# A change to a kernel

A Trainium2 kernel in raw Bass. Each change is traced through the code before it is run; then its result is given, and at the end why.

## The inputs

From the reference program:

~~~python
kernel_name = 'mk_hybrid_d1_jaxref_r8_d9f480'
~~~

The reference program's inputs, by name, type and shape:

~~~text
L0_attn_a_x: float32 [1, 2048, 128]
L0_attn_a_W_Q: float32 [128, 128]
L0_attn_a_W_K: float32 [128, 128]
L0_attn_a_W_V: float32 [128, 128]
L0_attn_a_W_O: float32 [128, 128]
L0_attn_b_w_qkv: float32 [384, 128]
L0_attn_b_w_out: float32 [128, 128]
L0_ffn_W_r: float32 [128, 128]
L0_ffn_W_k: float32 [128, 128]
L0_ffn_W_v: float32 [128, 128]
L0_ffn_mu_r: float32 [128]
L0_ffn_mu_k: float32 [128]
~~~

## The kernel

This version passes the check below. Parts that the changes do not touch are left out, as marked.

~~~python
from contextlib import ExitStack
from collections import namedtuple
from itertools import zip_longest
from math import factorial, floor
import numpy as np
import concourse.bass as bass
from concourse import mybir
F32 = mybir.dt.float32
BF16 = mybir.dt.bfloat16
F32R = mybir.dt.float32r
I32 = mybir.dt.int32
ALU = mybir.AluOpType
ACT = mybir.ActivationFunctionType
AX = mybir.AxisListType
P = 128
T = 2048
D = 128
H = 16
HD = D // H
TILES = T // P
CH = 512
NCH = T // CH
TPC = CH // P
G = H // 4
PAIRS = H // 2
EPS = 1e-5
HALVES = 2
PRODUCTS = HALVES * HALVES
POS_ROWS = 4
CONST_ROWS = POS_ROWS + HALVES
STRIDE, PROD_ROW, SHIFT_ROW = 8, 4, 56
SIDE = 64
BOUND = 30.0
SHIFT = -32.0
UNDERFLOW = 104.0
FAR_GROUPS = 2
LOG2_E, LN2_HIGH, LN2_LOW = 1.4426950408889634, 0.693359375, -2.12194440054690583e-4
TO_INTEGER = 1.5 * 2.0 ** 23
LEAST = -87.0
V1 = HD + 1
WARM_UP = 1
KEEP = 4
W_Q, W_K, W_V, W_O, W_R, W_KK, W_VV, W_QKV, W_OUT, MU_R, MU_K = (
    0, 128, 256, 384, 512, 640, 768, 896, 1280, 1408, 1409)
N_W = 1410
W_FIRST = W_O
C_ID, C_SAME, C_TRI, C_BLK, C_HM, C_CQ, C_SQ, C_CK, C_SK = 0, 128, 256, 384, 512, 528, 656, 784, 912
N_C = 1040
C_FIRST = C_BLK
B_ID, B_TRI = 0, 128
N_B = 256
def program(nc, x_in, w_in, c_in, cb_in, krow_in, qrow_in, out):
    with ExitStack() as ctx:
        def sb(name, shape, dt):
            return ctx.enter_context(nc.sbuf_tensor(name, shape, dt))
        def sem(name):
            return ctx.enter_context(nc.semaphore(name))
        ps = ctx.enter_context(nc.psum_tensor("ps", [P, 8, CH], F32))
# ... lines 59 to 81 left out
        negmax = sb("negmax", [P, H * TILES], F32)
        omu = sb("omu", [P, 2], F32)
        rden = sb("rden", [P, TILES * H], F32)
        parts_last = sb("parts_last", [P, 2, HALVES, CH], F32)
        with ExitStack() as rows:
            def row_tensor(name):
                return rows.enter_context(nc.sbuf_tensor(name, [P, PAIRS, CH], F32R))
            qr = [row_tensor(f"qr{n}") for n in range(NCH)]
            kr = [row_tensor(f"kr{n}") for n in range(NCH - 1)]
            with nc.sbuf_tensor("parts_mid", [P, 2, 2, HALVES, CH], F32) as parts_mid:
# ... lines 92 to 95 left out
        scr = sb("scr", [P, 16 * T], F32)
        xt_a = probs[:, 0:T]
        xh_a = probs[:, T:2 * T]
        area = [scr[:, T * i:T * (i + 1)] for i in range(13)]
        (att_t, xh, prev_r, prev_k, mix_rt, mix_k, relu_k, kact, gate_r, spare, xt_b, q_tmp, qft) = area
        k_rot, k_exp, k_relu, k_feat = gate_r, spare, relu_k, kact
        q_rot, q_exp, q_relu, q_feat = prev_r, prev_k, mix_rt, mix_k
        heads_out = mix_k
        k_tmp = att_t
        xt_f = scr[:, 13 * T:14 * T + 1]
        vb = scr[:, 14 * T + 8:14 * T + 8 + TILES * (D + 1)].rearrange("p (t n) -> p t n", t=TILES)
        kvb = scr[:, 15 * T + CH:15 * T + CH + D + H]
        w_mu = scr[:, 15 * T + 2 * CH:15 * T + 2 * CH + 2 * D].rearrange("p (i n) -> p i n", i=2)
        nmt = probs[:, 0:2 * P].rearrange("p (a q) -> p a q", a=2)
        far_x, far_n, far_p, far_probs = (probs[:, 2 * CH * i:2 * CH * (i + 1)].rearrange("p (h q) -> p h q", h=2) for i in range(1, 5))
        far_ot = probs[:, 10 * CH:11 * CH]
        nmp = probs[:, 2 * P:6 * P].rearrange("p (a i q) -> p a i q", a=2, i=HALVES)
        kc = nc.dram_tensor("kc", [NCH, 2, PAIRS, CONST_ROWS, CH], F32, kind="Internal").ap()
        qc = nc.dram_tensor("qc", [NCH, 2, PAIRS, CONST_ROWS, CH], F32, kind="Internal").ap()
        ms = nc.dram_tensor("ms", [2, P, HALVES, P], F32, kind="Internal").ap()
        def sems(names):
            return [sem(s) for s in names.split()]
        x_loaded = [sem(f"x_loaded{n}") for n in range(NCH)]
        x_again = [sem(f"x_again{n}") for n in range(NCH)]
        rows_loaded = [[[sem(f"{m}_rows_loaded{n}_{side}") for side in range(2)] for m in "qk"] for n in range(NCH)]
# ... lines 121 to 123 left out
        w_loaded, w_rest, c_loaded, c_rest, cb_loaded, stored = sems("w_loaded w_rest c_loaded c_rest cb_loaded stored")
        ln1_ready = [sem(f"ln1_ready{n}") for n in range(NCH)]
        pool_ready, dve_step = sems("pool_ready dve_step")
        ln_var, ln_rstd, ln_shift, xh_ready, xt_psum, xt_ready = (
            [sem(f"{s}{i}") for i in range(4)] for s in ("ln_var", "ln_rstd", "ln_shift", "xh_ready", "xt_psum", "xt_ready"))
# ... lines 129 to 135 left out
        s_done, exp_done, mask_done, pv_done, ot_ready, o_recip, o_norm = sems(
            "s_done exp_done mask_done pv_done ot_ready o_recip o_norm")
        att_ready, y_psum, y_added = sems("att_ready y_psum y_added")
        mu_ready, shifted, mixed, fk_psum, fr_psum, relu_ready, gate_ready, kact_ready, fv_psum, f_added = sems(
            "mu_ready shifted mixed fk_psum fr_psum relu_ready gate_ready kact_ready fv_psum f_added")
# ... lines 141 to 143 left out
        ident = cs[:, C_ID:C_ID + P]
        block = ctx.enter_context(nc.Block())
        def live(c, pair, kb):
            reach = floor((2 * BOUND + UNDERFLOW) * 2.0 ** (pair + 1)) + 1
            return max(0, P * kb - CH * c), min(CH, P * (kb + 1) - 1 + reach - CH * c)
        def pair_blocks(c, pair):
            diagonal = [(TPC * c + j, *live(c, pair, TPC * c + j)) for j in range(TPC)]
            diagonal[0] = (TPC * c, 0, CH)
            full = [(kb, *live(c, pair, kb)) for kb in range(TPC * c) if live(c, pair, kb)[1] > 0]
            if not full:
                return diagonal
            mixed_in = min(TPC - 1, len(full))
            order = [b for pair_of in zip(diagonal, full[:mixed_in]) for b in pair_of]
            return order + diagonal[mixed_in:] + full[mixed_in:]
        def far_blocks(c, pair):
            near = {kb: w1 for kb, _, w1 in pair_blocks(c, pair)}
            return [(kb, near.get(kb, 0)) for kb in range(TPC * (c + 1)) if near.get(kb, 0) < CH]
        Unit = namedtuple("Unit", "c g i lane n last blocks masked step masks")
        ORDER = ((1, 1), (1, 2), (1, 3), (0, 0), (0, 1), (0, 2), (0, 3), (1, 0), (2, 1), (2, 2), (2, 3), (2, 0), (3, 1), (3, 2), (3, 0), (3, 3))
        def units_of(group, lane):
            c, g = group
            both = list(zip_longest(*(pair_blocks(c, 2 * g + u) for u in range(2))))
            return [(c, g, i, lane, i == len(both) - 1, blocks) for i, blocks in enumerate(both)]
        plan = []
# ... lines 168 to 174 left out
        ends = [unit for unit in plan if unit.last]
        place = {(unit.c, unit.g): k for k, unit in enumerate(ends)}
        TURN, SCALE = 1, 2
        assert all(b.n - a.n >= SCALE for a, b in zip(ends, ends[1:]))
        STEPS = plan[-1].step + sum(b is not None for b in plan[-1].blocks)
        def step_of(unit, u):
            return unit.step + (u if unit.blocks[0] else 0)
        def steps_with(unit):
            return unit.step + sum(b is not None for b in unit.blocks)
        def probs_slot(unit):
            i = unit.n
            if i % 4 == 1:
                return x[:, :, :].rearrange("p t d -> p (t d)").rearrange("p (h q) -> p h q", h=4)
            k = (0, 0, 1, 2)[i % 4]
            return probs[:, k * 4 * CH:(k + 1) * 4 * CH].rearrange("p (h q) -> p h q", h=4)
        def at_least(eng, s, count):
            if count > 0:
                eng.wait_ge(s, count)
        def cols(n):
            return slice(CH * n, CH * (n + 1))
        def tiles(n):
            return slice(TPC * n, TPC * (n + 1))
        def ln_apply(engine, waits, l, n, dst):
            waits.wait_ge(ln_rstd[l], n + 1)
            for j in range(TPC):
                ins = engine.tensor_scalar(dst[:, P * j:P * (j + 1)], x[:, TPC * n + j, :], negmean[:, n, j:j + 1],
                                           rstd[:, n, j:j + 1], ALU.add, ALU.mult)
            ins.then_inc(xh_ready[l] if l != LN1 else ln1_ready[n], 1)
        def each(*stages):
            for stage in stages:
                for n in range(NCH):
                    stage(n)
        def in_turn(*stages):
            for n in range(NCH + len(stages) - 1):
                for i, stage in enumerate(stages):
                    if stage and 0 <= n - i < NCH:
                        stage(n - i)
        def but_first(stage):
            return lambda n: stage(n) if n else None
        def trail(first, second):
            for n in range(NCH + 1):
                if n < NCH:
                    first(n)
                if n:
                    second(n - 1)
        def low(n):
            return n
        def high(n):
            return 4 + n
        LN1, LN2, LN3, LN4 = range(4)
        ROW_LOADS = 16 * PRODUCTS
        CONST_LOADS = 16 * 2 * 2
        ZEROED = {(1, 1): 1, (0, 0): 2, (2, 1): 3, (2, 0): 4, (3, 0): 5, (3, 1): 6}
        @block.sync
        def _(sp):
            xd = x_in.rearrange("(t p) d -> p t d", p=P)
            def load_x(n):
                sp.dma_start(x[:, tiles(n), :], xd[:, tiles(n), :]).then_inc(x_loaded[n], 16)
            def wait_zeroed(n, m, sides):
                if (n, m) == (0, 1):
                    sp.wait_ge(first_zeroed, 1)
                elif (n, m) == (1, 0):
                    for side in sides:
                        sp.wait_ge(*((first_zeroed, 2), (half_zeroed, 1))[side])
                else:
                    sp.wait_ge(zeroed, ZEROED[n, m])
# ... lines 241 to 258 left out
            def copy_constants(i, a, b, m):
                dst, src = ((qc, qrow_in), (kc, krow_in))[m]
                sp.dma_start(dst[a:b].rearrange("n s j r t -> (n s j) (r t)"),
                             src[a:b].rearrange("n j t -> (n j) t")).then_inc(const_copied[i], 16)
            FIRST = ((0, 1), (1, 0), (1, 1))
# ... lines 264 to 288 left out
            for m in range(2):
                constant_rows(NCH - 1, m)
                for side in range(2):
                    product_rows(NCH - 1, m, side)
            sp.wait_ge(flag_ready, 1)
            small = sp.value_load(flag[0:1, 0:1], min_val=0, max_val=1)
            with sp.If(small == 0):
                for n in range(NCH):
                    sp.wait_ge(const_loaded[n][0], CONST_LOADS)
                sp.wait_ge(g_parts, 2)
                sp.dma_start(ms.rearrange("a p i q -> p a (i q)"), nmp.rearrange("p a i q -> p a (i q)")).then_inc(g_stored, 16)
                sp.wait_ge(g_stored, 16)
                for s in range(2):
                    a = SIDE * s + SHIFT_ROW
                    for n in range(NCH):
                        sp.dma_start(qr[n][a:a + HALVES, :, :].bitcast(F32).rearrange("i j (b q) -> i (j b) q", q=P),
                                     ms[s, 32 * n:32 * (n + 1)].rearrange("p i q -> i p q")).then_inc(g_rows, 16)
            sp.wait_ge(pv_done, 4 + 1 + max(unit.n for unit in plan if unit.n % 4 == 1))
            for n in range(NCH):
                sp.dma_start(x[:, tiles(n), :], xd[:, tiles(n), :]).then_inc(x_again[n], 16)
            od = out.rearrange("(t p) d -> p t d", p=P)
            for n in range(NCH):
                sp.wait_ge(f_added, NCH + n + 1)
                sp.dma_start(od[:, tiles(n), :], x[:, tiles(n), :]).then_inc(stored, 16)
            sp.wait_ge(stored, 16 * NCH)
        @block.gpsimd
        def _(pool):
            nc.gpsimd.memset(neghalf[:], -0.5).then_inc(pool_ready, 1)
            nc.gpsimd.memset(kr[1].bitcast(F32)[:, :, :], 0.0).then_inc(zeroed, 1)
            pool.wait_ge(pool_ready, 1)
            def rstd_of(l, n):
                pool.wait_ge(ln_var[l], n + 1)
                nc.gpsimd.tensor_tensor(rstd[:, n], veps[:, n], neghalf[:], ALU.pow).then_inc(ln_rstd[l], 1)
            def shift_of(l, n):
                rstd_of(l, n)
                pool.wait_ge(ln_rstd[l], n + 1)
                nc.gpsimd.tensor_tensor(shift_by[:, n], negmean[:, n], rstd[:, n], ALU.mult).then_inc(ln_shift[l], 1)
            def shift(f, n):
                pool.wait_ge(xt_ready[(LN2, LN4)[f]], n + 1)
                nc.gpsimd.tensor_scalar(prev_r[:, cols(n)], xt_f[:, cols(n)], omu[:, 0:1], 0.0, ALU.mult, ALU.add).then_inc(shifted, 1)
            def turned_qk(n):
                for s, (a, b) in enumerate(((q_rot, q_tmp), (k_rot, k_tmp))):
                    pool.wait_ge((rot_parts_q, rot_parts_k)[s], n + 1)
                    nc.gpsimd.tensor_tensor(a[:, cols(n)], a[:, cols(n)], b[:, cols(n)], ALU.add).then_inc(rot_ready, 1)
            for n in range(NCH):
                rstd_of(LN1, n)
# ... lines 335 to 340 left out
            for n in range(1, NCH - 1):
                for m in range(2):
                    for side in range(2):
                        pool.wait_ge(rows_loaded[n][m][side], ROW_LOADS)
            nc.gpsimd.memset(kr[3].bitcast(F32)[:, :, :], 0.0).then_inc(zeroed, 1)
            each(lambda n: shift_of(LN2, n), lambda n: shift(0, n))
            each(lambda n: shift_of(LN3, n))
            for n in range(NCH - 1):
                turned_qk(n)
            each(lambda n: shift_of(LN4, n), lambda n: shift(1, n))
        @block.scalar
        def _(act):
            act.wait_ge(pool_ready, 1)
            nc.scalar.activation(warm[:, 0:1], neghalf[:, 0:1], ACT.Exp).then_inc(exp_done, 3)
            for z, pairs in ((kr[0], PAIRS), (qr[1], PAIRS // 2)):
                nc.scalar.activation(z[:, 0:pairs, :].rearrange("p j t -> p (j t)"),
                                     neghalf[:, 0:1].broadcast_to([P, pairs * CH]), ACT.Copy, scale=0.0).then_inc(first_zeroed, 1)
            def turned(psum, ready, n, bank, dst):
                act.wait_ge(psum, n + 1)
                nc.scalar.copy(dst, ps[:, bank, :]).then_inc(ready, 1)
            def take_high(n, s):
                act.wait_ge(qk_psum, 2 * n + s + 1)
                nc.scalar.activation(parts[n][s][0].bitcast(F32R), ps[:, 4 + 2 * s + n % 2, :], ACT.Copy,
                                     scale=(float(HD) ** -0.5, 1.0)[s]).then_inc(hi_ready, 1)
            def take_xt(n):
                turned(xt_psum[LN1], xt_ready[LN1], n, 0, xt_a[:, cols(n)])
            def take_values(n):
                act.wait_ge(v_psum, n + 1)
                act.wait_ge(vaug_ready, 1)
                nc.scalar.copy(vaug[:, tiles(n), 0:H * V1].rearrange("p t (h v) -> p t h v", h=H)[:, :, :, 0:HD],
                               ps[:, 2 + n % 2, :].rearrange("p (t h v) -> p t h v", t=TPC, h=H)).then_inc(v_ready[n % 2], 1)
# ... lines 372 to 382 left out
            def exps(unit):
                slot = probs_slot(unit)
                act.wait_ge(pv_done, unit.n + 1)
                for u, block in enumerate(unit.blocks):
                    if block:
                        _, w0, w1 = block
                        n = step_of(unit, u)
                        act.wait_ge(s_done, n + 1)
                        b = 2 * (n % 3)
                        nc.scalar.activation(slot[:, 2 * u:2 * u + 2, w0:w1], ps[:, b:b + 2, w0:w1], ACT.Exp).then_inc(exp_done, 1)
            for unit in plan:
                exps(unit)
            def ln_act(l, n):
                act.wait_ge(ln_shift[l], n + 1)
                for j in range(TPC):
                    t = TPC * n + j
                    ins = nc.scalar.activation(xh[:, P * t:P * (t + 1)], x[:, t, :], ACT.Identity,
                                               bias=shift_by[:, n, j:j + 1], scale=rstd[:, n, j:j + 1])
                ins.then_inc(xh_ready[l], 1)
            def load_table(f):
                nc.scalar.activation(warm[:, 0:1], neghalf[:, 0:1], f)
            def relu(f, n):
                act.wait_ge(fk_psum, NCH * f + n + 1)
                nc.scalar.activation(relu_k[:, cols(n)], ps[:, high(n), :], ACT.Relu).then_inc(relu_ready, 1)
            def gate(f, n):
                act.wait_ge(fr_psum, NCH * f + n + 1)
                nc.scalar.activation(gate_r[:, cols(n)], ps[:, low(n), :], ACT.Sigmoid).then_inc(gate_ready, 1)
            def take_v(n):
                act.wait_ge(bv_psum, n + 1)
                nc.scalar.copy(vb[:, tiles(n), 0:D], ps[:, high(n), :].rearrange("p (t d) -> p t d", t=TPC)).then_inc(bv_ready, 1)
            def feature_parts(s, n):
                src, e, r = ((q_rot, q_exp, q_relu), (k_rot, k_exp, k_relu))[s]
                act.wait_ge(*((rot_ready, 2 * n + s + 1) if n < NCH - 1 else (rot_last, s + 1)))
                nc.scalar.activation(e[:, cols(n)], src[:, cols(n)], ACT.Exp).then_inc(feat_act, 1)
                nc.scalar.activation(r[:, cols(n)], src[:, cols(n)], ACT.Relu).then_inc(feat_act, 1)
            def turned_f(f, n):
                l = (LN2, LN4)[f]
                turned(xt_psum[l], xt_ready[l], n, low(n), xt_f[:, 1 + CH * n:1 + CH * (n + 1)])
            def last_gate(n):
                gate(0, n)
                if n == NCH - 1:
                    load_table(ACT.Exp)
            load_table(ACT.Sigmoid)
            ln_act(LN2, 0)
            turned_f(0, 0)
            in_turn(but_first(lambda n: ln_act(LN2, n)), but_first(lambda n: turned_f(0, n)), lambda n: relu(0, n), last_gate, None,
                    lambda n: ln_act(LN3, n),
                    lambda n: turned(xt_psum[LN3], xt_ready[LN3], n, low(n), xt_b[:, cols(n)]))
            trail(lambda n: [feature_parts(s, n) for s in range(2)], take_v)
            each(lambda n: turned(qft_psum, qft_ready, n, low(n), qft[:, cols(n)]),
                 lambda n: turned(nt_psum, nt_ready, n, low(n), att_t[:, cols(n)]))
# ... lines 434 to 436 left out
        def _(dve):
            steps = [0]
            def then(ins):
                steps[0] += 1
                ins.then_inc(dve_step, 1)
                dve.wait_ge(dve_step, steps[0])
            def ln_stats(l, n):
                for j in range(TPC):
                    steps[0] += 1
                    nc.vector.bn_stats(stats[:, n, j, :], x[:, TPC * n + j, :]).then_inc(dve_step, 1)
                for j in range(TPC):
                    dve.wait_ge(dve_step, steps[0] - TPC + 1 + j)
                    ins = nc.vector.bn_aggr(mv[:, n, j, :], stats[:, n, j, :])
                then(ins)
                nc.vector.tensor_scalar(negmean[:, n], mv[:, n, :, 0], -1.0, None, ALU.mult)
                nc.vector.tensor_scalar(veps[:, n], mv[:, n, :, 1], EPS, None, ALU.add).then_inc(ln_var[l], 1)
            def ln1_stats(n):
                dve.wait_ge(x_loaded[n], 16)
                ln_stats(LN1, n)
            def ln1_apply(n):
                if n % 2 == 0:
                    ln_apply(nc.vector, dve, LN1, n, xh_a[:, cols(n)])
            def low_half(n, s):
                dve.wait_ge(hi_ready, 2 * n + s + 1)
                nc.vector.scalar_tensor_tensor(parts[n][s][1], ps[:, 4 + 2 * s + n % 2, :], (float(HD) ** -0.5, 1.0)[s],
                                               parts[n][s][0], ALU.mult, ALU.subtract).then_inc(parts_ready, 1)
            def take_values(n):
                dve.wait_ge(v_psum, n + 1)
                nc.vector.tensor_copy(vaug[:, tiles(n), 0:H * V1].rearrange("p t (h v) -> p t h v", h=H)[:, :, :, 0:HD],
                                      ps[:, 2 + n % 2, :].rearrange("p (t h v) -> p t h v", t=TPC, h=H)).then_inc(v_ready[n % 2], 1)
# ... lines 467 to 522 left out
                def go(ins):
                    g_steps[0] += 1
                    ins.then_inc(g_step, 1)
                    dve.wait_ge(g_step, g_steps[0])
# ... lines 527 to 552 left out
            def turn_sums(k):
                dve.wait_ge(pv_done, 4 + ends[k].n + 1)
                at_least(dve, o_norm, k)
                nc.vector.transpose(ot[:], ps[:, 6 + ends[k].lane, :]).then_inc(ot_ready, 1)
            def scale(k):
                c, g = ends[k].c, ends[k].g
                for m in range(2):
                    if k == (place[0, 0], 0)[m]:
                        for side in range(2):
                            dve.wait_ge(rows_loaded[0][m][side], ROW_LOADS)
                dve.wait_ge(ot_ready, k + 1)
                sums = ot[:, :].rearrange("p (b r) -> p b r", r=32)
                if c > 0 and g < FAR_GROUPS:
                    then(nc.vector.tensor_tensor(summed[:], sums[:, :, 0:V1], far[:, FAR_GROUPS * (c - 1) + g], ALU.add))
                    sums = summed
                nc.vector.reciprocal(o_inv[:], sums[:, :, HD]).then_inc(o_recip, 1)
                dve.wait_ge(o_recip, k + 1)
                nc.vector.tensor_tensor(att[:, cols(c)].rearrange("p (b r) -> p b r", r=32)[:, :, HD * g:HD * (g + 1)], sums[:, :, 0:HD],
                                        o_inv[:].unsqueeze(2).broadcast_to([P, 4 * TPC, HD]), ALU.mult).then_inc(o_norm, 1)
                if k == max(place[c, i] for i in range(G)):
                    dve.wait_ge(o_norm, k + 1)
                    nc.vector.transpose(att_t[:, cols(c)], att[:, cols(c)]).then_inc(att_ready, 1)
            def follow(unit):
                if unit.masked:
                    w0 = unit.blocks[0][1]
                    slot = probs_slot(unit)[:, :, w0:w0 + P]
                    dve.wait_ge(exp_done, 3 + steps_with(unit))
                    nc.vector.tensor_tensor(slot, slot, cs[:, C_TRI:C_TRI + P].unsqueeze(1).broadcast_to([P, 4, P]),
                                            ALU.min).then_inc(mask_done, 1)
                for k, end in enumerate(ends):
                    if unit.n == end.n + TURN:
                        turn_sums(k)
                    if unit.n == end.n + SCALE:
                        scale(k)
            for unit in plan:
                follow(unit)
            turn_sums(len(ends) - 1)
            scale(len(ends) - 1)
            dve.wait_ge(c_rest, 16)
            dve.wait_ge(w_rest, 16)
            nc.vector.tensor_scalar(omu[:, :], w[:, MU_R:MU_K + 1], -1.0, 1.0, ALU.mult, ALU.add).then_inc(dve_step, 1)
            steps[0] += 1
            dve.wait_ge(dve_step, steps[0])
            nc.vector.memset(vb[:, :, D:D + 1], 1.0)
            nc.vector.memset(xt_f[:, 0:1], 0.0)
            nc.vector.tensor_scalar(w_mu[:, 0], w[:, W_KK:W_KK + D], w[:, MU_K:MU_K + 1], None, ALU.mult)
            nc.vector.tensor_scalar(w_mu[:, 1], w[:, W_KK:W_KK + D], omu[:, 1:2], None, ALU.mult).then_inc(mu_ready, 1)
            def add_y(n):
                dve.wait_ge(x_again[n], 16)
                dve.wait_ge(y_psum, n + 1)
                nc.vector.tensor_tensor(x[:, tiles(n), :], ps[:, high(n), :].rearrange("p (t d) -> p t d", t=TPC), x[:, tiles(n), :],
                                        ALU.add).then_inc(y_added, 1)
                dve.wait_ge(y_added, n + 1)
                ln_stats(LN2, n)
            def mix_r(f, n):
                dve.wait_ge(shifted, NCH * f + n + 1)
                nc.vector.scalar_tensor_tensor(mix_rt[:, cols(n)], xt_f[:, 1 + CH * n:1 + CH * (n + 1)], w[:, MU_R:MU_R + 1],
                                               prev_r[:, cols(n)], ALU.mult, ALU.add).then_inc(mixed, 1)
            def k_squared(f, n):
                dve.wait_ge(relu_ready, NCH * f + n + 1)
                nc.vector.scalar_tensor_tensor(kact[:, cols(n)], ps[:, high(n), :], 0.0, relu_k[:, cols(n)],
                                               ALU.max, ALU.mult).then_inc(kact_ready, 1)
            def add_mix(f, n, l):
                dve.wait_ge(gate_ready, NCH * f + n + 1)
                dve.wait_ge(fv_psum, NCH * f + n + 1)
                then(nc.vector.tensor_tensor(gate_r[:, cols(n)], ps[:, high(n), :], gate_r[:, cols(n)], ALU.mult))
                nc.vector.tensor_tensor(x[:, tiles(n), :], x[:, tiles(n), :], gate_r[:, cols(n)].rearrange("p (t d) -> p t d", t=TPC),
                                        ALU.add).then_inc(f_added, 1)
                if l is not None:
                    dve.wait_ge(f_added, NCH * f + n + 1)
                    ln_stats(l, n)
            def rope(s, n):
                rot, tmp_all, bank, c_cos, c_sin = ((q_rot, q_tmp, high(n), C_CQ, C_SQ), (k_rot, k_tmp, low(n), C_CK, C_SK))[s]
                dve.wait_ge((bq_psum, bk_psum)[s], n + 1)
                a = ps[:, bank, :].rearrange("p (t h e) -> p t h e", t=TPC, h=H)
                cos, sin = (cs[:, c0 + HD * TPC * n:c0 + HD * TPC * (n + 1)].rearrange("p (t e) -> p t e", t=TPC).unsqueeze(2)
                            for c0 in (c_cos, c_sin))
                r, tmp = (z[:, cols(n)].rearrange("p (t h e) -> p t h e", t=TPC, h=H) for z in (rot, tmp_all))
                e = HD // 2
                nc.vector.tensor_tensor(r, a, cos.broadcast_to([P, TPC, H, HD]), ALU.mult)
                nc.vector.tensor_tensor(tmp[:, :, :, 0:e], a[:, :, :, e:], sin[:, :, :, 0:e].broadcast_to([P, TPC, H, e]), ALU.mult)
                nc.vector.tensor_tensor(tmp[:, :, :, e:], a[:, :, :, 0:e], sin[:, :, :, e:].broadcast_to([P, TPC, H, e]),
                                        ALU.mult).then_inc((rot_parts_q, rot_parts_k)[s], 1)
                if n == NCH - 1:
                    dve.wait_ge((rot_parts_q, rot_parts_k)[s], NCH)
                    nc.vector.tensor_tensor(rot[:, cols(n)], rot[:, cols(n)], tmp_all[:, cols(n)], ALU.add).then_inc(rot_last, 1)
            def features(n):
                for s, (e, r, feat) in enumerate(((q_exp, q_relu, q_feat), (k_exp, k_relu, k_feat))):
                    dve.wait_ge(feat_act, 4 * n + 2 * s + 2)
                    nc.vector.scalar_tensor_tensor(feat[:, cols(n)], e[:, cols(n)], 1.0, r[:, cols(n)],
                                                   ALU.min, ALU.add).then_inc(feat_ready, 1)
            each(add_y)
            trail(lambda n: (mix_r(0, n), k_squared(0, n)), lambda n: add_mix(0, n, LN3))
            for n in range(NCH + 2):
                if n < NCH:
                    rope(0, n)
                    rope(1, n)
# ... lines 650 to 652 left out
            nc.vector.tensor_tensor(kvb[:, 0:D], ps[:, high(0), 0:D], cs[:, C_BLK:C_BLK + D], ALU.mult)
            nc.vector.tensor_scalar(kvb[:, D:D + H], cs[:, C_HM:C_HM + H], ps[:, high(0), D:D + 1], None, ALU.mult).then_inc(kv_ready, 1)
            def divide(n):
                dve.wait_ge(n_psum, n + 1)
# ... lines 657 to 663 left out
            def add_y2(n):
                dve.wait_ge(y2_psum, n + 1)
                nc.vector.tensor_tensor(x[:, tiles(n), :], ps[:, high(n), :].rearrange("p (t d) -> p t d", t=TPC), x[:, tiles(n), :],
                                        ALU.add).then_inc(y2_added, 1)
                dve.wait_ge(y2_added, n + 1)
                ln_stats(LN4, n)
# ... lines 670 to 673 left out
        def _(pe):
            def turn(src, bank, done):
                for j in range(TPC):
                    ins = nc.tensor.transpose(ps[:, bank, P * j:P * (j + 1)], src[:, P * j:P * (j + 1)], ident)
                ins.then_inc(done, 1)
            def natural(bank, src, c0):
                for j in range(TPC):
                    ins = nc.tensor.matmul(ps[:, bank, P * j:P * (j + 1)], src[:, P * j:P * (j + 1)], w[:, c0:c0 + D],
                                           start=True, stop=True)
                return ins
            def turn_ln1(n):
                pe.wait_ge(ln1_ready[n], 1)
                at_least(pe, xt_ready[LN1], n)
                turn(xh_a[:, cols(n)], 0, xt_psum[LN1])
            def query_or_key(n, s):
                pe.wait_ge(xt_ready[LN1], n + 1)
                if n >= 2:
                    pe.wait_ge(parts_ready, 2 * (n - 2) + s + 1)
                nc.tensor.matmul(ps[:, 4 + 2 * s + n % 2, :], w[:, (W_Q, W_K)[s]:(W_Q, W_K)[s] + D], xt_a[:, cols(n)],
                                 start=True, stop=True).then_inc(qk_psum, 1)
            def values(n):
                at_least(pe, v_ready[n % 2], n // 2)
                natural(2 + n % 2, xt_a[:, cols(n)], W_V).then_inc(v_psum, 1)
            def gram_products():
                for i, c0 in enumerate((W_Q, W_K)):
                    ins = nc.tensor.matmul(ps[:, 1, P * i:P * (i + 1)], w[:, c0:c0 + D], w[:, c0:c0 + D], start=True, stop=True)
                ins.then_inc(gram_psum, 1)
            def fourth_powers():
                pe.wait_ge(gram_ready, 1)
                for i in range(2):
                    ins = nc.tensor.matmul(ps[:, 1, P * i:P * (i + 1)], gram[:, i, :], gram[:, 1 - i, :], start=True, stop=True)
                ins.then_inc(turns_psum, 1)
            def sum_of_heads():
                pe.wait_ge(fourth_ready, 1)
                nc.tensor.matmul(ps[0:1, 1, 0:P], fourth[:, :], cs[:, C_SAME:C_SAME + P], start=True, stop=True).then_inc(bound_psum, 1)
# ... lines 709 to 714 left out
            def wait_rows(n, m, side):
                if (n, m, side) not in rows_seen:
                    rows_seen.add((n, m, side))
                    pe.wait_ge(const_loaded[n][m], CONST_LOADS)
                    pe.wait_ge(rows_loaded[n][m][side], ROW_LOADS)
            def keep_clock(count, bank):
                for _ in range(count):
                    nc.tensor.matmul(ps[:, bank, 0:2 * P], cb[:, B_ID:B_ID + P], cb[:, 0:2 * P], start=True, stop=True)
            def turn_ahead(n):
                if n + 1 < NCH:
                    turn_ln1(n + 1)
# ... lines 726 to 797 left out
            def score(unit, u):
                if unit is None or unit.blocks[u] is None:
                    return
                kb, w0, w1 = unit.blocks[u]
                n = step_of(unit, u)
                wait_rows(unit.c, 0, unit.g // 2)
                wait_rows(kb // TPC, 1, unit.g // 2)
                pe.wait_ge(exp_done, n + 1)
                for v in range(2):
                    a, j = SIDE * v, 2 * unit.g + u
                    ins = nc.tensor.matmul(ps[:, 2 * (n % 3) + v, w0:w1],
                                           kr[kb // TPC][a:a + SIDE, j, P * (kb % TPC):P * (kb % TPC + 1)],
                                           qr[unit.c][a:a + SIDE, j, w0:w1], start=True, stop=True)
                ins.then_inc(s_done, 1)
            def weigh(unit):
                if unit.i == 0:
                    ended = [place[e.c, e.g] for e in ends if e.lane == unit.lane and e.n < unit.n]
                    if ended:
                        pe.wait_ge(ot_ready, 1 + max(ended))
                pe.wait_ge(exp_done, 3 + steps_with(unit))
                if unit.masked:
                    pe.wait_ge(mask_done, unit.masks + 1)
                for v in range(4):
                    if unit.blocks[v // 2]:
                        kb, w0, w1 = unit.blocks[v // 2]
                        h = 4 * unit.g + v
                        ins = nc.tensor.matmul(ps[32 * v:32 * v + V1, 6 + unit.lane, w0:w1], vaug[:, kb, V1 * h:V1 * (h + 1)],
                                               probs_slot(unit)[:, v, w0:w1],
                                               start=(unit.i == 0), stop=unit.last, skip_group_check=True)
                ins.then_inc(pv_done, 1)
            pe.wait_ge(v_ready[0], NCH // 2)
            pe.wait_ge(v_ready[1], NCH // 2)
            pe.wait_ge(parts_ready, 2 * NCH)
            nc.tensor.matmul(ps[:, 6, 0:2 * P], cb[:, B_ID:B_ID + P], cb[:, 0:2 * P], start=True, stop=True).then_inc(branched, 1)
            keep_clock(KEEP, 6)
            for unit in plan[:2]:
# ... lines 834 to 837 left out
                if unit.n:
                    weigh(plan[unit.n - 1])
                score(ahead, 1)
            weigh(plan[-1])
            def stage(ready, free):
                for s, count in (ready, free):
                    at_least(pe, s, count)
            def project(n):
                stage((att_ready, n + 1), (ot_ready, G * NCH) if n == 3 else (exp_done, 3 + STEPS))
                natural(high(n), att_t[:, cols(n)], W_O).then_inc(y_psum, 1)
            def turn_ln2(n):
                stage((xh_ready[LN2], n + 1), (exp_done, 3 + STEPS))
                turn(xh[:, cols(n)], low(n), xt_psum[LN2])
            def mix_k_in(f, n):
                stage((xt_ready[(LN2, LN4)[f]], n + 1), ((y_added, y2_added)[f], n + 1))
                pe.wait_ge(mu_ready, 1)
                for i in range(2):
                    ins = nc.tensor.matmul(ps[:, high(n), :], w_mu[:, i], xt_f[:, CH * n + 1 - i:CH * (n + 1) + 1 - i],
                                           start=(i == 0), stop=(i == 1))
                ins.then_inc(fk_psum, 1)
            def mix_r_in(f, n):
                stage((mixed, NCH * f + n + 1), (xt_ready[(LN2, LN4)[f]], n + 1))
                ins = natural(low(n), mix_rt[:, cols(n)], W_R)
                ins.then_inc(fr_psum, 1)
            def mix_out(f, n):
                stage((kact_ready, NCH * f + n + 1), (kact_ready, NCH * f + n + 1))
                natural(high(n), kact[:, cols(n)], W_VV).then_inc(fv_psum, 1)
            def turn_ln3(n):
                stage((xh_ready[LN3], n + 1), (gate_ready, n + 1))
                turn(xh[:, cols(n)], low(n), xt_psum[LN3])
            def q_b(n):
                stage((xt_ready[LN3], n + 1), (f_added, n + 1))
                natural(high(n), xt_b[:, cols(n)], W_QKV).then_inc(bq_psum, 1)
            def k_b(n):
                stage((xt_ready[LN3], n + 1), (xt_ready[LN3], n + 1))
                natural(low(n), xt_b[:, cols(n)], W_QKV + D).then_inc(bk_psum, 1)
            def v_b(n):
                stage((xt_ready[LN3], n + 1), (rot_parts_q, n + 1))
                natural(high(n), xt_b[:, cols(n)], W_QKV + 2 * D).then_inc(bv_psum, 1)
            def turn_q(n):
                stage((feat_ready, 2 * n + 1), (rot_parts_k, n + 1))
                turn(q_feat[:, cols(n)], low(n), qft_psum)
            def summarize(n):
                stage((feat_ready, 2 * n + 2), (bv_ready, n + 1))
                for j in range(TPC):
                    t = TPC * n + j
                    ins = nc.tensor.matmul(ps[:, high(0), 0:D + 1], k_feat[:, P * t:P * (t + 1)], vb[:, t, :],
                                           start=(t == 0), stop=(t == TILES - 1))
                if n == NCH - 1:
                    ins.then_inc(kv_psum, 1)
            def numerators(n):
                stage((kv_ready, 1), (qft_ready, NCH))
                for j in range(TPC):
                    t = TPC * n + j
                    ins = nc.tensor.matmul(ps[:, t // 2, t % 2 * (CH // 2):t % 2 * (CH // 2) + D + H], qft[:, P * t:P * (t + 1)],
                                           kvb[:, 0:D + H], start=True, stop=True)
                ins.then_inc(n_psum, 1)
            def turn_heads(n):
                stage((n_ready, n + 1), (n_ready, n // 2 + 1))
                turn(heads_out[:, cols(n)], low(n), nt_psum)
            def project_b(n):
                stage((nt_ready, n + 1), (n_ready, high(n) // 2 + 1))
                natural(high(n), att_t[:, cols(n)], W_OUT).then_inc(y2_psum, 1)
            def turn_ln4(n):
                stage((xh_ready[LN4], n + 1), (nt_ready, n + 1))
                turn(xh[:, cols(n)], low(n), xt_psum[LN4])
            pe.wait_ge(w_rest, 16)
            for n in range(NCH - 1):
                project(n)
            project(NCH - 1)
            turn_ln2(0)
            mix_k_in(0, 0)
            def mix_rv(f, n):
                mix_r_in(f, n)
                mix_out(f, n)
            in_turn(but_first(turn_ln2), but_first(lambda n: mix_k_in(0, n)), lambda n: mix_rv(0, n), None, None, turn_ln3, lambda n: (q_b(n), k_b(n)))
            each(v_b, lambda n: (turn_q(n), summarize(n)),
                 numerators)
            for n in range(NCH - 1):
# ... lines 917 to 928 left out
    def high(a):
        return (np.ascontiguousarray(a, f).view(np.uint32) & np.uint32(0xFFFFF000)).view(f)
    def bits(a):
        return (np.ascontiguousarray(a, f).view(np.uint32) >> np.uint32(16)).astype(np.uint16)
# ... lines 933 to 957 left out
def kernel(L0_attn_a_x, L0_attn_a_W_Q, L0_attn_a_W_K, L0_attn_a_W_V, L0_attn_a_W_O, L0_attn_b_w_qkv, L0_attn_b_w_out,
# ... lines 959 to 974 left out
    args = [nc.dram_tensor(name, a.shape, mybir.dt.from_np(a.dtype), kind="ExternalInput").ap() for name, a in arrays.items()]
    out = nc.dram_tensor("out_y", (T, D), F32, kind="ExternalOutput").ap()
# ... lines 977 to 980 left out
~~~

## The check

Each version is built for the chip and then run in the instruction-level simulator with its race detector on. The run must end, and the outputs must be finite and agree with the reference within bounds. A version can fail by a data race, a semaphore race, a deadlock, NaN or inf, wrong values, a read of memory that it has not written, or a refusal by the build. The simulator fills memory that was never written with NaN and refuses most reads of bytes that still belong to an earlier tile. The race detector takes semaphore waits and drains, with what follows from them, as order. Queue order serves between TensorE's matmuls and transposes, except in the row-tile case below; on another engine it does not order a compute instruction's write after an earlier compute instruction's read, whatever the distance. It also counts as data races, when nothing orders them, two engines on one PSUM bank and 32-partition quadrant, reads included; two matmuls from different row tiles of one tiling mode into one bank and quadrant; and two Pool instructions in which different Q7 cores both read or both write the same 16 partitions, the cores being counted from each operand's start partition. A wait on an engine's compute instruction covers its earlier compute instructions. Most reads of SBUF or PSUM bytes last written under another tensor's name are refused, padding included.

## Change 1, to the kernel above

~~~diff
--- before.py
+++ after.py
@@ -96,16 +96,16 @@
         scr = sb("scr", [P, 16 * T], F32)
         xt_a = probs[:, 0:T]
         xh_a = probs[:, T:2 * T]
-        area = [scr[:, T * i:T * (i + 1)] for i in range(13)]
-        (att_t, xh, prev_r, prev_k, mix_rt, mix_k, relu_k, kact, gate_r, spare, xt_b, q_tmp, qft) = area
+        xt_f = scr[:, 2 * T:3 * T + 1]
+        area = [scr[:, T * i:T * (i + 1)] for i in range(2)] + [scr[:, T * i + 8:T * (i + 1) + 8] for i in range(3, 14)]
+        (att_t, xh, prev_r, mix_rt, mix_k, relu_k, kact, gate_r, spare, xt_b, q_tmp, qft, prev_k) = area
         k_rot, k_exp, k_relu, k_feat = gate_r, spare, relu_k, kact
         q_rot, q_exp, q_relu, q_feat = prev_r, prev_k, mix_rt, mix_k
         heads_out = mix_k
         k_tmp = att_t
-        xt_f = scr[:, 13 * T:14 * T + 1]
         vb = scr[:, 14 * T + 8:14 * T + 8 + TILES * (D + 1)].rearrange("p (t n) -> p t n", t=TILES)
         kvb = scr[:, 15 * T + CH:15 * T + CH + D + H]
-        w_mu = scr[:, 15 * T + 2 * CH:15 * T + 2 * CH + 2 * D].rearrange("p (i n) -> p i n", i=2)
+        w_mu = negmax[:, :].rearrange("p (i n) -> p i n", i=2)
         nmt = probs[:, 0:2 * P].rearrange("p (a q) -> p a q", a=2)
         far_x, far_n, far_p, far_probs = (probs[:, 2 * CH * i:2 * CH * (i + 1)].rearrange("p (h q) -> p h q", h=2) for i in range(1, 5))
         far_ot = probs[:, 10 * CH:11 * CH]
@@ -175,16 +175,25 @@
         ends = [unit for unit in plan if unit.last]
         place = {(unit.c, unit.g): k for k, unit in enumerate(ends)}
         TURN, SCALE = 1, 2
+        X_BACK = 8
+        TILE_AT, TAKEN_AT = (2, 4, 6, 8), 9
+        ASIDE = {9: (0, 0), 10: (0, 1), 12: (0, 2), 13: (1, 0), 14: (1, 1), 15: (1, 2)}
+        ASIDES = 3
+        assert all(ends[k].i >= TAKEN_AT for k in ASIDE)
         assert all(b.n - a.n >= SCALE for a, b in zip(ends, ends[1:]))
         STEPS = plan[-1].step + sum(b is not None for b in plan[-1].blocks)
         def step_of(unit, u):
             return unit.step + (u if unit.blocks[0] else 0)
         def steps_with(unit):
             return unit.step + sum(b is not None for b in unit.blocks)
+        def in_x(unit):
+            return unit.n % 4 == 1 and place[unit.c, unit.g] < X_BACK
         def probs_slot(unit):
             i = unit.n
+            if in_x(unit):
+                return x[:, :, :].rearrange("p t d -> p (t d)").rearrange("p (h q) -> p h q", h=4)
             if i % 4 == 1:
-                return x[:, :, :].rearrange("p t d -> p (t d)").rearrange("p (h q) -> p h q", h=4)
+                return parts_last[:, :, :, :].rearrange("p m i q -> p (m i) q")
             k = (0, 0, 1, 2)[i % 4]
             return probs[:, k * 4 * CH:(k + 1) * 4 * CH].rearrange("p (h q) -> p h q", h=4)
         def at_least(eng, s, count):
@@ -303,7 +312,7 @@
                     for n in range(NCH):
                         sp.dma_start(qr[n][a:a + HALVES, :, :].bitcast(F32).rearrange("i j (b q) -> i (j b) q", q=P),
                                      ms[s, 32 * n:32 * (n + 1)].rearrange("p i q -> i p q")).then_inc(g_rows, 16)
-            sp.wait_ge(pv_done, 4 + 1 + max(unit.n for unit in plan if unit.n % 4 == 1))
+            sp.wait_ge(pv_done, 4 + 1 + max(unit.n for unit in plan if in_x(unit)))
             for n in range(NCH):
                 sp.dma_start(x[:, tiles(n), :], xd[:, tiles(n), :]).then_inc(x_again[n], 16)
             od = out.rearrange("(t p) d -> p t d", p=P)
@@ -343,7 +352,10 @@
                     for side in range(2):
                         pool.wait_ge(rows_loaded[n][m][side], ROW_LOADS)
             nc.gpsimd.memset(kr[3].bitcast(F32)[:, :, :], 0.0).then_inc(zeroed, 1)
-            each(lambda n: shift_of(LN2, n), lambda n: shift(0, n))
+            for n in range(ASIDES):
+                rstd_of(LN2, n)
+            shift_of(LN2, NCH - 1)
+            shift(0, NCH - 1)
             each(lambda n: shift_of(LN3, n))
             for n in range(NCH - 1):
                 turned_qk(n)
@@ -383,6 +395,10 @@
             def exps(unit):
                 slot = probs_slot(unit)
                 act.wait_ge(pv_done, unit.n + 1)
+                if unit.n == min(other.n for other in plan if other.n % 4 == 1 and not in_x(other)):
+                    for m in range(2):
+                        for side in range(2):
+                            act.wait_ge(rows_loaded[NCH - 1][m][side], ROW_LOADS)
                 for u, block in enumerate(unit.blocks):
                     if block:
                         _, w0, w1 = block
@@ -418,16 +434,27 @@
             def turned_f(f, n):
                 l = (LN2, LN4)[f]
                 turned(xt_psum[l], xt_ready[l], n, low(n), xt_f[:, 1 + CH * n:1 + CH * (n + 1)])
-            def last_gate(n):
-                gate(0, n)
-                if n == NCH - 1:
-                    load_table(ACT.Exp)
+            def turned_b(n):
+                turned(xt_psum[LN3], xt_ready[LN3], n, low(n), xt_b[:, cols(n)])
             load_table(ACT.Sigmoid)
-            ln_act(LN2, 0)
-            turned_f(0, 0)
-            in_turn(but_first(lambda n: ln_act(LN2, n)), but_first(lambda n: turned_f(0, n)), lambda n: relu(0, n), last_gate, None,
-                    lambda n: ln_act(LN3, n),
-                    lambda n: turned(xt_psum[LN3], xt_ready[LN3], n, low(n), xt_b[:, cols(n)]))
+            for n in range(ASIDES):
+                relu(0, n)
+            gate(0, 0)
+            gate(0, 1)
+            ln_act(LN2, 3)
+            gate(0, 2)
+            turned_f(0, 3)
+            ln_act(LN3, 0)
+            relu(0, 3)
+            turned_b(0)
+            ln_act(LN3, 1)
+            turned_b(1)
+            gate(0, 3)
+            load_table(ACT.Exp)
+            ln_act(LN3, 2)
+            turned_b(2)
+            ln_act(LN3, 3)
+            turned_b(3)
             trail(lambda n: [feature_parts(s, n) for s in range(2)], take_v)
             each(lambda n: turned(qft_psum, qft_ready, n, low(n), qft[:, cols(n)]),
                  lambda n: turned(nt_psum, nt_ready, n, low(n), att_t[:, cols(n)]))
@@ -572,6 +599,40 @@
                 if k == max(place[c, i] for i in range(G)):
                     dve.wait_ge(o_norm, k + 1)
                     nc.vector.transpose(att_t[:, cols(c)], att[:, cols(c)]).then_inc(att_ready, 1)
+            def add_y(n, bank):
+                dve.wait_ge(x_again[n], 16)
+                dve.wait_ge(y_psum, n + 1)
+                nc.vector.tensor_tensor(x[:, tiles(n), :], ps[:, bank, :].rearrange("p (t d) -> p t d", t=TPC), x[:, tiles(n), :],
+                                        ALU.add).then_inc(y_added, 1)
+                dve.wait_ge(y_added, n + 1)
+                ln_stats(LN2, n)
+            def mixes(n, bank):
+                dve.wait_ge(xt_psum[LN2], n + 1)
+                nc.vector.tensor_copy(xt_f[:, 1 + CH * n:1 + CH * (n + 1)], ps[:, bank, :]).then_inc(xt_ready[LN2], 1)
+                dve.wait_ge(xt_ready[LN2], n + 1)
+                now, last = xt_f[:, 1 + CH * n:1 + CH * (n + 1)], xt_f[:, cols(n)]
+                nc.vector.tensor_scalar(prev_r[:, cols(n)], last, omu[:, 0:1], None, ALU.mult)
+                then(nc.vector.tensor_scalar(mix_k[:, cols(n)], last, omu[:, 1:2], None, ALU.mult))
+                then(nc.vector.scalar_tensor_tensor(mix_k[:, cols(n)], now, w[:, MU_K:MU_K + 1], mix_k[:, cols(n)], ALU.mult, ALU.add))
+                nc.vector.scalar_tensor_tensor(mix_rt[:, cols(n)], now, w[:, MU_R:MU_R + 1], prev_r[:, cols(n)],
+                                               ALU.mult, ALU.add).then_inc(mixed, 1)
+            def weights_of_mixes():
+                dve.wait_ge(c_rest, 16)
+                dve.wait_ge(w_rest, 16)
+                then(nc.vector.tensor_scalar(omu[:, :], w[:, MU_R:MU_K + 1], -1.0, 1.0, ALU.mult, ALU.add))
+                nc.vector.memset(xt_f[:, 0:1], 0.0)
+                nc.vector.tensor_scalar(w_mu[:, 0], w[:, W_KK:W_KK + D], w[:, MU_K:MU_K + 1], None, ALU.mult)
+                nc.vector.tensor_scalar(w_mu[:, 1], w[:, W_KK:W_KK + D], omu[:, 1:2], None, ALU.mult).then_inc(mu_ready, 1)
+            def aside(k):
+                turn, n = ASIDE[k]
+                bank = 6 + 1 - ends[k].lane
+                if turn:
+                    mixes(n, bank)
+                else:
+                    if n == 0:
+                        weights_of_mixes()
+                    add_y(n, bank)
+                    ln_apply(nc.vector, dve, LN2, n, xh[:, cols(n)])
             def follow(unit):
                 if unit.masked:
                     w0 = unit.blocks[0][1]
@@ -584,28 +645,15 @@
                         turn_sums(k)
                     if unit.n == end.n + SCALE:
                         scale(k)
+                if place[unit.c, unit.g] in ASIDE and unit.i == TAKEN_AT:
+                    aside(place[unit.c, unit.g])
             for unit in plan:
                 follow(unit)
             turn_sums(len(ends) - 1)
             scale(len(ends) - 1)
-            dve.wait_ge(c_rest, 16)
-            dve.wait_ge(w_rest, 16)
-            nc.vector.tensor_scalar(omu[:, :], w[:, MU_R:MU_K + 1], -1.0, 1.0, ALU.mult, ALU.add).then_inc(dve_step, 1)
-            steps[0] += 1
-            dve.wait_ge(dve_step, steps[0])
             nc.vector.memset(vb[:, :, D:D + 1], 1.0)
-            nc.vector.memset(xt_f[:, 0:1], 0.0)
-            nc.vector.tensor_scalar(w_mu[:, 0], w[:, W_KK:W_KK + D], w[:, MU_K:MU_K + 1], None, ALU.mult)
-            nc.vector.tensor_scalar(w_mu[:, 1], w[:, W_KK:W_KK + D], omu[:, 1:2], None, ALU.mult).then_inc(mu_ready, 1)
-            def add_y(n):
-                dve.wait_ge(x_again[n], 16)
-                dve.wait_ge(y_psum, n + 1)
-                nc.vector.tensor_tensor(x[:, tiles(n), :], ps[:, high(n), :].rearrange("p (t d) -> p t d", t=TPC), x[:, tiles(n), :],
-                                        ALU.add).then_inc(y_added, 1)
-                dve.wait_ge(y_added, n + 1)
-                ln_stats(LN2, n)
             def mix_r(f, n):
-                dve.wait_ge(shifted, NCH * f + n + 1)
+                dve.wait_ge(shifted, f + (n + 1 if f else 1))
                 nc.vector.scalar_tensor_tensor(mix_rt[:, cols(n)], xt_f[:, 1 + CH * n:1 + CH * (n + 1)], w[:, MU_R:MU_R + 1],
                                                prev_r[:, cols(n)], ALU.mult, ALU.add).then_inc(mixed, 1)
             def k_squared(f, n):
@@ -641,9 +689,17 @@
                     dve.wait_ge(feat_act, 4 * n + 2 * s + 2)
                     nc.vector.scalar_tensor_tensor(feat[:, cols(n)], e[:, cols(n)], 1.0, r[:, cols(n)],
                                                    ALU.min, ALU.add).then_inc(feat_ready, 1)
-            each(add_y)
-            trail(lambda n: (mix_r(0, n), k_squared(0, n)), lambda n: add_mix(0, n, LN3))
-            for n in range(NCH + 2):
+            for n in range(ASIDES):
+                k_squared(0, n)
+            add_y(3, high(3))
+            for n in range(ASIDES):
+                add_mix(0, n, LN3)
+            mix_r(0, 3)
+            k_squared(0, 3)
+            rope(0, 0)
+            rope(1, 0)
+            add_mix(0, 3, LN3)
+            for n in range(1, NCH + 2):
                 if n < NCH:
                     rope(0, n)
                     rope(1, n)
@@ -814,6 +870,9 @@
                     ended = [place[e.c, e.g] for e in ends if e.lane == unit.lane and e.n < unit.n]
                     if ended:
                         pe.wait_ge(ot_ready, 1 + max(ended))
+                    if place[unit.c, unit.g] - 1 in ASIDE:
+                        turn, n = ASIDE[place[unit.c, unit.g] - 1]
+                        pe.wait_ge((y_added, xt_ready[LN2])[turn], n + 1)
                 pe.wait_ge(exp_done, 3 + steps_with(unit))
                 if unit.masked:
                     pe.wait_ge(mask_done, unit.masks + 1)
@@ -825,6 +884,24 @@
                                                probs_slot(unit)[:, v, w0:w1],
                                                start=(unit.i == 0), stop=unit.last, skip_group_check=True)
                 ins.then_inc(pv_done, 1)
+            def aside(unit):
+                k = place[unit.c, unit.g]
+                if k not in ASIDE or unit.i not in TILE_AT:
+                    return
+                turn, n = ASIDE[k]
+                j = TILE_AT.index(unit.i)
+                if j == 0:
+                    pe.wait_ge(ot_ready, k)
+                    pe.wait_ge(*((att_ready, n + 1), (xh_ready[LN2], n + 1))[turn])
+                    pe.wait_ge(w_rest, 16)
+                tile = ps[:, 6 + 1 - unit.lane, P * j:P * (j + 1)]
+                src = slice(CH * n + P * j, CH * n + P * (j + 1))
+                if turn:
+                    ins = nc.tensor.transpose(tile, xh[:, src], ident)
+                else:
+                    ins = nc.tensor.matmul(tile, att_t[:, src], w[:, W_O:W_O + D], start=True, stop=True)
+                if j == TPC - 1:
+                    ins.then_inc((y_psum, xt_psum[LN2])[turn], 1)
             pe.wait_ge(v_ready[0], NCH // 2)
             pe.wait_ge(v_ready[1], NCH // 2)
             pe.wait_ge(parts_ready, 2 * NCH)
@@ -838,6 +915,7 @@
                 if unit.n:
                     weigh(plan[unit.n - 1])
                 score(ahead, 1)
+                aside(unit)
             weigh(plan[-1])
             def stage(ready, free):
                 for s, count in (ready, free):
@@ -850,6 +928,10 @@
                 turn(xh[:, cols(n)], low(n), xt_psum[LN2])
             def mix_k_in(f, n):
                 stage((xt_ready[(LN2, LN4)[f]], n + 1), ((y_added, y2_added)[f], n + 1))
+                if f == 0 and n < ASIDES:
+                    stage((mixed, n + 1), (exp_done, 3 + STEPS))
+                    nc.tensor.matmul(ps[:, high(n), :], w[:, W_KK:W_KK + D], mix_k[:, cols(n)], start=True, stop=True).then_inc(fk_psum, 1)
+                    return
                 pe.wait_ge(mu_ready, 1)
                 for i in range(2):
                     ins = nc.tensor.matmul(ps[:, high(n), :], w_mu[:, i], xt_f[:, CH * n + 1 - i:CH * (n + 1) + 1 - i],
@@ -901,16 +983,25 @@
             def turn_ln4(n):
                 stage((xh_ready[LN4], n + 1), (nt_ready, n + 1))
                 turn(xh[:, cols(n)], low(n), xt_psum[LN4])
-            pe.wait_ge(w_rest, 16)
-            for n in range(NCH - 1):
-                project(n)
-            project(NCH - 1)
-            turn_ln2(0)
-            mix_k_in(0, 0)
             def mix_rv(f, n):
                 mix_r_in(f, n)
                 mix_out(f, n)
-            in_turn(but_first(turn_ln2), but_first(lambda n: mix_k_in(0, n)), lambda n: mix_rv(0, n), None, None, turn_ln3, lambda n: (q_b(n), k_b(n)))
+            def qk_b(n):
+                q_b(n)
+                k_b(n)
+            for n in range(ASIDES):
+                mix_k_in(0, n)
+            project(3)
+            for n in range(ASIDES):
+                mix_rv(0, n)
+            turn_ln2(3)
+            mix_k_in(0, 3)
+            turn_ln3(0)
+            qk_b(0)
+            mix_rv(0, 3)
+            for n in range(1, NCH):
+                turn_ln3(n)
+                qk_b(n)
             each(v_b, lambda n: (turn_q(n), summarize(n)),
                  numerators)
             for n in range(NCH - 1):
~~~

### Trace

1. Hunks in order.
- Layout: `xt_f` moves to `scr` 2T..3T+1; areas 3..13 shift by 8; `prev_k` goes last; `w_mu` aliases `negmax` (256 columns, fits 2×128).
- Constants `X_BACK`, `TILE_AT`, `TAKEN_AT`, `ASIDE`; slot 1 is `x` for groups below 8, then `parts_last`.
- SP: the reload of `x` waits only for `in_x` units.
- Pool: `rstd_of(LN2, 0..2)`, one `shift_of(LN2, 3)`, one `shift(0, 3)`.
- ACT: `rows_loaded[3]` wait in `exps`; explicit tail order.
- DVE: `add_y(n, bank)`, `mixes`, `weights_of_mixes`, `aside`; new count in `mix_r`; new tail.
- PE: wait in `weigh`, `aside` into bank `7 - lane`, one-matmul `mix_k_in`, new tail.

2. Build asserts. Places 9, 10, 12, 13, 14, 15 are groups (2,2), (2,3), (3,1), (3,2), (3,0), (3,3). Reach is 165·2^(pair+1), so 329 for pair 0 and 657 for pair 1. For (3,0), pair 1: `128*(kb+1)-1+657-1536 > 0` needs kb ≥ 6, giving 6 full plus 4 diagonal blocks, 10 units, last `i` = 9. `ends[14].i >= 9` holds exactly. (2,2) has 12 units; (3,1) has 16. Group (2,0), place 11, also has 10 units and no aside. The lane assignment is left out (lines 168 to 174).

3. Layout. `prev_k` ends at 14T+8, where `vb` begins; `xt_f` ends at 3T+1, below `prev_r` at 3T+8. During attention the new writes reach `mix_k`, up to 6T+8 columns, 49,184 bytes into `scr`. Which row tensors `scr` overlays depends on lines 92 to 95, left out.

4. Can the moved LN2 counts still be met? `ln_shift[LN2]` is incremented only in `shift_of`: `...ALU.mult).then_inc(ln_shift[l], 1)`. Before, `each(lambda n: shift_of(LN2, n), ...)` gave 4 increments. Now n = 0, 1, 2 run `rstd_of(LN2, n)`, which increments `ln_rstd[LN2]` only. `shift_of(LN2, NCH - 1)` calls `rstd_of` (ln_rstd to 4), waits `ln_rstd >= 4`, and increments `ln_shift[LN2]` once. Its final value is 1. The semaphores are per layer: `sem(f"{s}{i}") for i in range(4)`, so the increments for LN3 and LN4 go elsewhere. DVE's `ln_apply` increments `xh_ready[l]`, not `ln_shift`.

5. The waiter. The ACT tail calls `ln_act(LN2, 3)`, whose first line is unchanged: `act.wait_ge(ln_shift[l], n + 1)`, that is `ln_shift[LN2] >= 4`. The Pool lines left out (335 to 340) and the other omitted lines are not touched by the diff; in the passing version the 4 came from the removed `each`, one per n. The count stays at 1, and ACT stops here on every schedule that gets this far.

6. What stops behind it. PE: `turn_ln2(3)` waits `xh_ready[LN2] >= 4`; DVE's `ln_apply` gives 3, and the fourth belongs to `ln_act(LN2, 3)`. Before that, `mix_out(0, n)` needs only `kact_ready`, which arrives. DVE: `add_mix(0, 2, LN3)` waits `gate_ready >= 3`, and `gate(0, 2)` stands after `ln_act(LN2, 3)` on ACT. Pool: `shift(0, 3)` waits `xt_ready[LN2] >= 4`, from `turned_f(0, 3)`. SP waits `f_added >= 5`. All five engines end up waiting.

7. Does anything fail earlier, inside attention? First aside, k = 9, n = 0. PE at `i == 2` waits `ot_ready >= 9`, the `turn_sums(8)` that reads group 8's bank, issued by DVE at `end.n + 1`. If lanes alternate, that bank is `7 - lane`. Then `att_ready >= 1`. ORDER finishes chunk 0 at place 6 and chunk 1 at place 7, so counts 1, 2, 3 mean chunks 0, 1, 2 (chunk 2 at `scale(11)`). For k = 12, n = 2: `scale(11)` is issued in `follow` of unit `i == 1` of group 12, ahead of PE's `aside` at `i == 2`; it needs `turn_sums(11)`, from `weigh` of group 11's last unit, already issued. No cycle forms.

8. Bank hand-back. `weigh` at `i == 0` of the next group waits `y_added` or `xt_ready[LN2] >= n + 1` before `start=True`. After k = 15, `project(3)` writes bank 7 and `mix_k_in(0, 2)` writes bank 6. `mix_k_in(0, 2)` waits `xt_ready >= 3` and `mixed >= 3`, covering the copy out of the aside bank. It has no wait on `ot_ready >= 16`. Is bank 6 the accumulator of group 15? If `ends[15].lane` is 0, DVE's `turn_sums(15)` reads bank 6 while the matmul may overwrite it: `mixed >= 3` comes from `follow` at `i == 9`, before `turn_sums(15)`, and `exp_done` is ACT's. If the lane is 1, bank 7 is guarded by `(ot_ready, G * NCH)` in `project(3)`. In the passing code `project(2)` wrote bank 6 with only `att_ready >= 3` and `exp_done`, and the `ot_ready` wait sits on n == 3 alone; that constant fits lane 1 for place 15, as alternating lanes from 0 give. Closed on that constant.

9. `x`. SP reloads after `pv_done` covers the last `in_x` weigh, which followed its exps and mask. `add_y` waits `x_again[n] >= 16`. Later slot-1 units use `parts_last`, shape [P, 4, 512]; the DMAs that read it are covered by `rows_loaded[3]`, and `low_half` precedes `parts_ready`, which PE waited on before scoring. Its earlier float32r write in `take_high` and its use as a matmul operand depend on `probs`' dtype and `parts`, left out.

10. Inside `mixes`. `now` is waited through `xt_ready`. `xt_f[:, 0:1]` is memset on DVE long before, covered by later `then` waits. `prev_r` is written with no increment, but the next `then` waits on a later DVE instruction, and a wait covers earlier ones. `mix_k` is updated in place after `then`. `ln_apply` reads `negmean` after `ln_rstd`, which follows `ln_var`, incremented after the `negmean` write. The write of `w_mu` over `negmax` follows readers in lines left out.

11. Tail counts. `mixed` gets 3 from `mixes` and 1 from `mix_r(0, 3)`; `shifted` gets 1, then 4, and `f + (n + 1 if f else 1)` gives 1, then 2..5. These agree. `relu(0, n)` reads banks 4..6 after `fk_psum`, which waited `exp_done >= 3 + STEPS`. `mix_r_in` writes banks 0..2 after the same PE wait. `k_squared` reads the bank after `relu_ready`.

12. Weighing. The unmet `ln_shift[LN2] >= 4` is certain on every schedule that reaches the tail. Possible earlier faults are the `scr` overlay on live row tensors, `negmax` reuse and the use of `parts_last`, all resting on omitted lines; the printed lines show none of them. The forecast is a deadlock with ACT stuck in `ln_act(LN2, 3)`.

Verdict before the run: it deadlocks (chance of passing: 2 in 100).

### Result

The version deadlocked.

~~~text
DeadlockException: Deadlock detected!
simulate(): machine quiescent with 29 timeline(s) still parked — deadlock:
  core 0 I-1170: parked on SemWait { wait: SyncWait { sync_type: semaphore, id: 158, ant_name: Some("ln_shift1"), wait_mode: sem_ge_imm, wait_value: Some(4), wait_reg: None }, receive_overhead_ns: 8 }
  core 0 I-264: parked on SemWait { wait: SyncWait { sync_type: semaphore, id: 218, ant_name: Some("f_added"), wait_mode: sem_ge_imm, wait_value: Some(5), wait_reg: None }, receive_overhead_ns: 0 }
  core 0 I-321: parked on SemWait { wait: SyncWait { sync_type: semaphore, id: 170, ant_name: Some("xt_ready1"), wait_mode: sem_ge_imm, wait_value: Some(4), wait_reg: None }, receive_overhead_ns: 35 }
[cut]
~~~

## Trying a fix

Steps 4 and 5 found this: I-1170 is ACT's `ln_shift1` wait for 4, against a single increment from `shift_of(LN2, NCH - 1)`. The `f_added` 5 and `xt_ready1` 4 waits follow, as step 6 says. LN2 therefore needs count 1; Pool's unused shifts stay removed.

~~~diff
--- before.py
+++ after.py
@@ -410,5 +410,5 @@
                 exps(unit)
             def ln_act(l, n):
-                act.wait_ge(ln_shift[l], n + 1)
+                act.wait_ge(ln_shift[l], 1 if l == LN2 else n + 1)
                 for j in range(TPC):
                     t = TPC * n + j
~~~

The only LN2 shift is that of chunk 3, so count 1 orders ACT after the values it reads. Then `xh_ready`, `xt_ready` and `gate_ready` reach 4, and the recounted tail waits close without a cycle. LN3 and LN4 keep their counts. What remains is a race or wrong value in the tail that never ran, or in an overlay set by left-out lines. Chance of passing: 77 in 100.

The patched version passed the check.

The run confirms the cure: ACT's wait now asks for the increment that its operands need, and the reordered tail completes without a race or wrong values; the patched version was not run on a chip. It gives up no overlap and no part of the change. "the tail that never ran" is too wide: ACT's `relu(0, 0..2)` and first two gates precede the stuck wait. The literal 1 holds while `shift_of` serves one chunk of LN2.

## Why change 1 failed

A wait value must be reachable by the increments issued; this follows from the code's arithmetic. Before the change, `each(lambda n: shift_of(LN2, n), ...)` gave one increment per chunk, which met `n + 1`. The one left follows Pool's wait `ln_rstd >= 4`, so a wait for it covers the bias and the scale that `ln_act(LN2, 3)` reads. A chip would hang too (not run): the Trainium skill, "Debugging Trainium Hangs", names unsatisfiable semaphore waits.

The trace in hindsight. Steps 4 and 5 decided it, and the message bears out step 6 for the two waits it shows besides ACT's. Step 2 is false in "Reach is 165·2^(pair+1)": `2 * BOUND + UNDERFLOW` is 164, so reach is 164·2^(pair+1) + 1; its 329, 657 and unit counts are right. Step 3's "up to 6T+8 columns" is too high: the asides write chunks 0 to 2 of `mix_k`, which end at 5T+8+3·CH. Steps 2, 3, 7, 8, 9 and 10 rested on left-out lines, step 8 on a lane inferred from a constant. The patched version differs in one wait only, so the doubts on the `scr` overlay, `negmax` reuse, `parts_last` and bank 6 raised no fault in the simulator.

To carry over. When a change drops increments of a semaphore, for instance because another engine takes some trips of a stage, recount the value that the semaphore can reach before each wait on it, and compare it with the value that the wait asks for.
